# A change to a kernel

A Trainium2 kernel in raw Bass. Each change is traced through the code before it is run; then its result is given, and at the end why.

## The inputs

From the reference program:

~~~python
kernel_name = 'mk_seq_postln_d1_jaxref_r8_e421c1'
~~~

The reference program's inputs, by name, type and shape:

~~~text
L0_attn_x: float32 [4, 256, 512]
L0_attn_wq: float32 [512, 512]
L0_attn_wk: float32 [512, 512]
L0_attn_wv: float32 [512, 512]
L0_attn_wo: float32 [512, 512]
L0_ffn_w_gate: float32 [1376, 512]
L0_ffn_w_up: float32 [1376, 512]
L0_ffn_w_down: float32 [512, 1376]
~~~

## The kernel

This version passes the check below. Parts that the changes do not touch are left out, as marked.

~~~python
import concourse.bass as bass
from concourse import mybir
from contextlib import ExitStack
F32 = mybir.dt.float32
F32R = mybir.dt.float32r
BF16 = mybir.dt.bfloat16
ALU = mybir.AluOpType
ACT = mybir.ActivationFunctionType
P = 128
B, T, C, H, D = 4, 256, 512, 32, 16
INTER = 1376
NI = -(-INTER // P)
NT = T // P
NTT = B * NT
NC = C // P
SW = 3 * P
BIG = 1.0e30
HUGE = 3.0e38
DEEP = 20.0
SLOT = 8 * D
SROWS = 6 * D
QPAIR = 2
OCT = 8
PAIRS = H // QPAIR
OCTS = H // OCT
NP = B * PAIRS
NO = B * OCTS
NQ = NP // 2
MCOLS = 72
MROWS = SROWS + 2 * OCT
Q_AT = (slice(0, 3), slice(3, 6, 2), slice(4, 5))
K_AT = (slice(2, 5), slice(1, 6, 4), slice(0, 1))
PIECE1, PIECE2 = 2, 5
QUARTER = 0.25
TO_HALVES = 2.0 ** 23 - 512
TO_WHOLES = 1024 - QUARTER
FROM_WHOLES = -(2.0 ** 23 + 512)
EPS = 1e-5
HALF = 512
NHALF = B * T // HALF
K_ID = 0
K_MASK = K_ID + P
K_ROT = K_MASK + 2 * P
K_HALF = K_ROT + 4 * NT
NK = K_HALF + 1
LAG_ST, LAG_CUT, LAG_PV, LAG_M = 7, 8, 10, 5
STEPS = NP + LAG_PV - 1
R_PTS = 8
FIRST = ((2, 1, 3), (3, 4, 3), (4, 7, 4), (5, 11, 4))
DENSE = [("proj", m, 0, (0, 1, 4, 5, 0, 1)[m], -1, 0) for m in range(6)] + [("proj", t, 1, 6 + t, -1, 0) for t in range(NT)]
# ... lines 51 to 68 left out
PIECE_STEPS = (2, 3, 6, 10)
HALF0_STEPS = ({5: [0], 6: [1], 7: [2], 8: [3]}, {8: [0], 9: [1], 10: [2], 11: [3]})
HALF1_STEPS = ({}, {0: [0], 1: [1], 2: [2], 3: [3]})
SECOND_Q = (2, 3)
GU_STEPS = (3 * PAIRS - 1, 3 * PAIRS + 4, 3 * PAIRS + 9, 3 * PAIRS + 12)
EARLY = 2
LO_COLS = 256
WARM_SCORES = {PAIRS: 2}
WARM_PV = {3 * PAIRS + 4: 3, 3 * PAIRS + 6: 2}
DOWN = [(t, 0, C) for t in range(NTT - 1)] + [(NTT - 1, 0, C // 2), (NTT - 1, C // 2, C)]
def chunks(item):
    return NC if item[0] in ("proj", "outp", "gate", "up") else 1
def ended(g):
    return [i for i in DENSE if i[5] and i[4] + i[5] - 1 == g]
def split_at(g):
    return [b * OCTS + c for b in range(B) for c in range(OCTS) if (b + 1) * PAIRS + PIECE_STEPS[c] == g]
UNITS = [(0, c, 1) for c in range(NC)] + [(w, c, 2) for w in (1, 2, 3) for c in range(0, NC, 2)]
def layer(nc, xT, x, wqkvo, wgu, wd, consts, out):
    ctx = ExitStack()
    with ctx:
        def sb(name, shape, dt, where=ctx):
            return where.enter_context(nc.sbuf_tensor(name, shape, dt))
        K = sb("K", [P, NK], F32)
        ident = K[:, K_ID:K_ID + P]
        Y03 = sb("Y03", [P, 4 * C], F32)
        XH, XR, XL = [None] * 2, [None] * 2, [None] * 2
# ... lines 95 to 102 left out
        def weights(w):
            return ((WQH[:, 0, :, :], WQL[:, 0, :, :]), (WQH[:, 1, :, :], WQL[:, 1, :, :]), (WVH, WVL), (WOH, WOL))[w]
        def y_tile(t):
            return (Y03, Y47)[t // 4][:, (t % 4) * C:(t % 4 + 1) * C]
        ph1 = ctx.enter_context(ExitStack())
        WQH = sb("WQH", [P, 2, NC, C], F32R, ph1)
        WQL = sb("WQL", [P, 2, NC, C], F32R, ph1)
        WVH = sb("WVH", [P, NC, C], F32R, ph1)
        WVL = sb("WVL", [P, NC, C], F32R, ph1)
# ... lines 112 to 116 left out
        RQ = sb("RQ", [P, 4, C], F32, ph1)
        QS = sb("QS", [P, 2, NT, H // 2 * P], BF16, ph1)
        QT = [sb(f"QT{o}", [P, 2, OCT, T], BF16, ph1) for o in range(OCTS)]
        SM = sb("SM", [P, 3, SW], BF16, ph1)
# ... lines 121 to 124 left out
        ON = sb("ON", [P, NC, T], F32, ph1)
        OH = sb("OH", [P, NC, T], F32R, ph1)
        OL = sb("OL", [P, NC, T], F32R, ph1)
        OTT = sb("OTT", [P, 2, T], F32, ph1)
        OPK = sb("OPK", [P, T], F32, ph1)
        spare = sb("spare", [P, T], F32, ph1)
        PTS = sb("PTS", [P, R_PTS, 2 * T], F32, ph1)
        MT = sb("MT", [P, 2, T], BF16, ph1)
        table = sb("table", [P, 1], F32, ph1)
        V = sb("V", [P, 2, NT, H, 2 * D], F32, ph1)
        WOH = sb("WOH", [P, NC, C], F32R, ph1)
        WOL = sb("WOL", [P, NC, C], F32R, ph1)
        RES = sb("RES", [P, NT, C], F32, ph1)
        MP = sb("MP", [P, 2, NT, MCOLS], BF16, ph1)
        nb = sb("nb", [P, 2, NT, OCT], F32, ph1)
        identb = sb("identb", [P, P], BF16, ph1)
        rden = sb("rden", [P, 2, T // 32], F32, ph1)
        mv = sb("mv", [P, NT, 8], F32, ph1)
# ... lines 143 to 150 left out
        NS = 4
        GH = sb("GH", [P, NS, 2 * NC * P], F32R)
        GL = sb("GL", [P, NS, 2 * NC * P], F32R)
        YH = [sb("YH0", [P, NC, HALF], F32R)]
        YL = [sb("YL0", [P, NC, HALF], F32R)]
# ... lines 156 to 165 left out
        IQ = sb("IQ", [P, NI * B * T], F32R)
        DH = sb("DH", [P, NI, C], F32R)
        DL = sb("DL", [P, NI, C], F32R)
        bank = [ctx.enter_context(nc.psum_tensor(f"bank{i}", [P, 512], F32)) for i in range(4)]
        s_pair = ctx.enter_context(nc.psum_tensor("s_pair", [P, 2, 512], F32))
        st_pair = ctx.enter_context(nc.psum_tensor("st_pair", [P, 2, 512], F32))
        bank += [s_pair[:, 0, :], s_pair[:, 1, :], st_pair[:, 0, :], st_pair[:, 1, :]]
        bAV = bank[2]
        bS = (bank[4], bank[5], bank[3])
        bD, bG, bU = bank[2:4], bank[4:6], bank[6:8]
        bAhead = bank[3]
        def down_bank(j):
            return bank[2 + j % 3]
        names = """w_in0 w_in1 w_in2 w_in3 w_in4 w_in5 w_in6 w_in7 w_in8 w_in9 k_in x_in0 x_in1 x_in2 x_in3 xh0 xl0 xl1 xt_in0 xt_in1 xn_in gu_in0 gu_in1 wd_in0 wd_in1
                   ident pads pads2 v_init w_hi w_lo wo_lo xh xl
                   proj vals t1 rope hi rest mid lo v_sb stk00 stk01 stk02 stk03 stk10 stk11 stk12 stk13 stk20 stk21 stk22 stk23 stk30 stk31 stk32 stk33 sc mx mp0 mp mt_t mt_c mq0 mq1 stt pr cut pv tt rd pk on oh ol yp
                   res ln_dve ln_var ln_rstd y_out yt yh yl
                   gu_hi gu_lo wd_hi wd_lo g_mm u_mm gu_out sil uv f_clip f_abs f_sgn f_whole iq
                   dn o_abs o_sgn o_half o_whole o_cut o_sum z_st z_mv z_var z_rstd z_out stored0 stored1""".split()
        S = {n: ctx.enter_context(nc.semaphore("s_" + n)) for n in names}
        block = ctx.enter_context(nc.Block())
        def wait(eng, name, value):
            if not (isinstance(value, int) and value <= 0):
                eng.wait_ge(S[name], value)
        def pieces(n, half):
            return QS2 if (n, half) == (0, 1) else QS
        def slots(n, m, half, at):
            a, t = divmod(m, NT)
            return pieces(n, half)[:, a, t, :].rearrange("p (h k d) -> p h k d", k=8, d=D)[:, :, at, :]
        def by_block(tile):
            return tile.rearrange("p a (k n) -> p a k n", n=2 * D)
        def normalise_packed(eng):
            r = rden[:, :, :].rearrange("p a (k o) -> p a k o", o=1).broadcast_to((P, 2, T // 32, D))
            return eng.tensor_tensor(OPK[:, :].rearrange("p (k a d) -> p a k d", a=2, d=D), by_block(OTT[:, :, :])[:, :, :, 0:D], r, ALU.mult)
        def max_slots(r):
            return MP[:, r, :, 0:2 * OCT].rearrange("p t (k h) -> p t k h", k=2)
        def rotated(m, half):
            heads = slice(half * (H // 2), (half + 1) * (H // 2))
            return RQ[:, m, :].rearrange("p (h o d) -> p h o d", o=1, d=D)[:, heads, :, :]
        @block.sync
        def _(sp):
            def load_xt(b):
                wait(sp, "proj", (b - 1) * 4)
                wait(sp, "vals", (b - 1) * NT)
                sp.dma_start(XR[b % 2][:, :, :], xT[b].rearrange("(c p) t -> p c t", p=P)).then_inc(S[f"xt_in{b % 2}"], 16)
            def load_xn(b):
                wait(sp, "y_out", b * NT)
                sp.dma_start(RES[:, :, :], x[b].rearrange("(t p) c -> p t c", p=P)).then_inc(S["xn_in"], 16)
            def stacks(k):
                b, o = divmod(k, OCTS)
                wait(sp, "stt", OCT // QPAIR * (k - OCTS) + OCT // QPAIR)
                for a in range(2):
                    for t in range(NT):
                        sp.wait_ge(S["lo"], b * 8 + (o // 2) * 4 + a * NT + t + 1)
                        sp.dma_start_transpose(QT[o][:, a, :, t * P:(t + 1) * P],
                                               pieces(b, o // 2)[:, a, t, (o % 2) * OCT * P:(o % 2 + 1) * OCT * P]).then_inc(S[f"stk{o}{a * NT + t}"], 16)
            def load_gu(i, slot):
                sp.wait_ge(S["proj"], 4 * (B - 1))
                sp.wait_ge(S["vals"], NT * (B - 1))
                wait(sp, "gu_lo", i - 1)
                sp.dma_start(gu_raw[:, slot, :], wgu[bass.ds(i, 1)].rearrange("o p n -> p (o n)")).then_inc(S[f"gu_in{slot}"], 16)
            def load_wd(i, slot):
                wait(sp, "wd_lo", i - 1)
                sp.dma_start(wd_raw[:, slot, :], wd[bass.ds(i, 1)].rearrange("o p n -> p (o n)")).then_inc(S[f"wd_in{slot}"], 16)
# ... lines 230 to 237 left out
            load_xn(0)
            for k in range(NO):
                stacks(k)
                if k == 1:
# ... lines 242 to 276 left out
        def _(pool):
# ... lines 278 to 282 left out
            def split_gu(i, raw, slot):
                pool.wait_ge(S["gu_hi"], i + 1)
                for k in range(2 * NC * P // LO_COLS):
                    cols = slice(k * LO_COLS, (k + 1) * LO_COLS)
                    last = nc.gpsimd.tensor_tensor(GL[:, slot, cols], gu_raw[:, raw, cols], GH[:, slot, cols].bitcast(F32), ALU.subtract)
                last.then_inc(S["gu_lo"], 1)
            def split_wd(i, slot):
                pool.wait_ge(S["wd_hi"], i + 1)
                at = bass.ds(i, 1)
                for k in range(C // LO_COLS):
                    cols = slice(k * LO_COLS, (k + 1) * LO_COLS)
                    last = nc.gpsimd.tensor_tensor(DL[:, at, cols].rearrange("p o n -> p (o n)"), wd_raw[:, slot, cols],
                                                   DH[:, at, cols].rearrange("p o n -> p (o n)").bitcast(F32), ALU.subtract)
                last.then_inc(S["wd_lo"], 1)
            def x_lo(n):
                pool.wait_ge(S["xh"], n)
                for c in range(NC):
                    last = nc.gpsimd.tensor_tensor(XL[n % 2][:, c, :], XR[n % 2][:, c, :], XH[n % 2][:, c, :].bitcast(F32), ALU.subtract)
                last.then_inc(S["xl"], 1)
            def wo_lo(u):
                w, c, n = UNITS[u]
                pool.wait_ge(S["w_hi"], u + 1)
                for k in range(n * C // LO_COLS):
                    at, cols = c + k * LO_COLS // C, slice(k * LO_COLS % C, k * LO_COLS % C + LO_COLS)
                    last = nc.gpsimd.tensor_tensor(WOL[:, at, cols], w_raw[:, w, at, cols], WOH[:, at, cols].bitcast(F32), ALU.subtract)
                last.then_inc(S["wo_lo"], 1)
            def rest(n, half, m):
                pool.wait_ge(S["hi"], n * 8 + half * 4 + m + 1)
                nc.gpsimd.tensor_tensor(rotated(m, half), rotated(m, half), slots(n, m, half, slice(PIECE1, PIECE1 + 1)), ALU.subtract).then_inc(S["rest"], 1)
            def third_piece(n, half, m):
                pool.wait_ge(S["mid"], n * 8 + half * 4 + m + 1)
                at = (Q_AT, K_AT)[m // NT][2]
                nc.gpsimd.tensor_tensor(slots(n, m, half, at), rotated(m, half), slots(n, m, half, slice(PIECE2, PIECE2 + 1)), ALU.subtract).then_inc(S["lo"], 1)
            def rstd(n, t):
                pool.wait_ge(S["ln_var"], n * NT + t + 1)
                nc.gpsimd.tensor_tensor(mv[:, t, 3:4], mv[:, t, 2:3], K[:, K_HALF:K_HALF + 1], ALU.pow).then_inc(S["ln_rstd"], 1)
            def cut(p):
                pool.wait_ge(S["pr"], p + 1)
                r = 2 * p % R_PTS
                own = PTS[:, r:r + 2, :].rearrange("p h (k q) -> p (h k) q", q=T)[:, :, 0:P]
                nc.gpsimd.affine_select(own, own, [[0, 4], [1, P]], ALU.is_ge, zero, base=0, channel_multiplier=-1).then_inc(S["cut"], 1)
            def normalise(o):
                pool.wait_ge(S["rd"], o + 1)
                wait(pool, "on", o)
                normalise_packed(nc.gpsimd).then_inc(S["pk"], 1)
            def chan_lo(o):
                c = o % OCTS
                pool.wait_ge(S["oh"], o + 1)
                nc.gpsimd.tensor_tensor(OL[:, c, :], ON[:, c, :], OH[:, c, :].bitcast(F32), ALU.subtract).then_inc(S["ol"], 1)
            zero = nc.gpsimd.to_reg(0.0)
            pool.wait_ge(S["w_lo"], NC + 2)
            pool.wait_ge(S["pads"], 2)
            fixed = QS[:, :, :, :].rearrange("p a t (h k) -> p (a t) h k", k=P), QS2[:, :, :, :].rearrange("p a t (h k) -> p (a t) h k", k=P)
            nc.gpsimd.tensor_copy(fixed[1][:, :, :, SROWS:P], fixed[0][:, :, :, SROWS:P]).then_inc(S["pads2"], 1)
            rest(0, 0, 0)
            rest(0, 0, 1)
            third_piece(0, 0, 0)
            rest(0, 0, 2)
            third_piece(0, 0, 1)
            rest(0, 0, 3)
            third_piece(0, 0, 2)
            third_piece(0, 0, 3)
            for m in range(2 * NT):
                rest(0, 1, m)
                if m:
                    third_piece(0, 1, m - 1)
            third_piece(0, 1, 3)
            wo_lo(8)
            wo_lo(9)
            for g in range(STEPS):
                b, s = divmod(g, PAIRS)
                if b > 1 and s == 2:
                    rstd(b - 2, 1)
                if LAG_CUT <= g < NP + LAG_CUT:
                    cut(g - LAG_CUT)
                if b < B:
                    for m in HALF1_STEPS[b > 0].get(s, []):
                        rest(b, 1, m)
                        if m:
                            third_piece(b, 1, m - 1)
                        if m == 3:
                            third_piece(b, 1, m)
                if b + 1 < B:
                    for m in HALF0_STEPS[b > 0].get(s, []):
                        rest(b + 1, 0, m)
                        if m:
                            third_piece(b + 1, 0, m - 1)
                    if s == max(HALF0_STEPS[b > 0]):
                        third_piece(b + 1, 0, 3)
                if g > LAG_PV + 2 and (g - LAG_PV - 3) % 4 == 0:
                    normalise((g - LAG_PV - 3) // 4)
                for k in split_at(g):
                    chan_lo(k)
                if b + 2 < B and s == 14:
                    x_lo(b + 2)
                if 0 < b < B and s == PAIRS - 1:
                    rstd(b - 1, 0)
                if g in GU_STEPS:
                    i = GU_STEPS.index(g)
                    split_gu(i, i % 2, i)
            rstd(B - 1, 0)
            rstd(B - 1, 1)
            split_wd(0, 0)
            split_wd(1, 1)
            split_gu(4, 0, 0)
            split_wd(2, 0)
            split_gu(5, 1, 1)
            split_wd(3, 1)
            with pool.Fori(NS, NI - 3, 2) as i:
                for u in range(2):
                    split_gu(i + u + 2, u, u)
                    split_wd(i + u, u)
            split_gu(NI - 1, 0, 0)
            for i in range(NI - 3, NI):
                split_wd(i, i % 2)
            for t in range(NTT):
                pool.wait_ge(S["z_var"], t + 1)
                nc.gpsimd.tensor_tensor(mz[:, t % 2, 3:4], mz[:, t % 2, 2:3], K[:, K_HALF:K_HALF + 1], ALU.pow).then_inc(S["z_rstd"], 1)
        @block.scalar
        def _(act):
            def w_hi(u):
                w, c, n = UNITS[u]
                act.wait_ge(S[f"w_in{u}"], 16)
                nc.scalar.activation(weights(w)[0][:, c:c + n, :], w_raw[:, w, c:c + n, :], ACT.Copy).then_inc(S["w_hi"], 1)
            def x_hi_first(c):
                act.wait_ge(S[f"x_in{c}"], 16)
                nc.scalar.activation(XH[0][:, c, :], XR[0][:, c, :], ACT.Copy).then_inc(S["xh0"], 1)
            def x_hi(n):
                act.wait_ge(S[f"xt_in{n % 2}"], (n + 1) // 2 * 16)
                wait(act, "proj", (n - 1) * 4)
                wait(act, "vals", (n - 1) * NT)
                nc.scalar.activation(XH[n % 2][:, :, :], XR[n % 2][:, :, :], ACT.Copy).then_inc(S["xh"], 1)
            def sine(n, m, at):
                a, t = divmod(m, NT)
                act.wait_ge(S["proj"], n * 4 + m + 1)
                wait(act, "rope", n * 4 + m - 1)
                sin = K[:, K_ROT + 4 * t + 2 * a + 1:K_ROT + 4 * t + 2 * a + 2]
                nc.scalar.activation(T1[:, m % 2, :], bank[at][:, :], ACT.Copy, scale=sin).then_inc(S["t1"], 1)
            def values(n, t, at):
                act.wait_ge(S["vals"], n * NT + t + 1)
                wait(act, "pv", (n - 1) * (H // 4))
                act.wait_ge(S["v_init"], 5)
                nc.scalar.activation(V[:, n % 2, t, :, 0:D], bank[at][:, :].rearrange("p (h d) -> p h d", d=D), ACT.Copy).then_inc(S["v_sb"], 1)
            def first_piece(n, half, m):
                act.wait_ge(S["rope"], n * 4 + m + 1)
                if half or n == 1:
                    for i in range(2) if n else ():
                        act.wait_ge(S[f"stk{i}{m}"], 16 * (n + half))
                else:
                    for i in range(2):
                        wait(act, f"stk{2 + i}{m}", 16 * n)
                if (n, half) == (0, 1):
                    act.wait_ge(S["pads2"], 1)
                at = (Q_AT, K_AT)[m // NT][0]
                nc.scalar.activation(slots(n, m, half, at), rotated(m, half).broadcast_to((P, H // 2, 3, D)), ACT.Copy).then_inc(S["hi"], 1)
            def second_piece(n, half, m):
                act.wait_ge(S["rest"], n * 8 + half * 4 + m + 1)
                at = (Q_AT, K_AT)[m // NT][1]
                nc.scalar.activation(slots(n, m, half, at), rotated(m, half).broadcast_to((P, H // 2, 2, D)), ACT.Copy).then_inc(S["mid"], 1)
            def max_out(g):
                act.wait_ge(S["mt_t"], g + 1)
                wait(act, f"mq{g % 2}", 16 * (g // 2))
                nc.scalar.activation(MT[0:2 * OCT, g % 2, :], bAV[0:2 * OCT, T:2 * T], ACT.Copy).then_inc(S["mt_c"], 1)
            def max_rows(g):
                act.wait_ge(S["mt_c"], g + 1)
                act.dma_start(QT[g % OCTS][SROWS:MROWS, 0, :, :],
                              MT[0:2 * OCT, g % 2, :].rearrange("p (o t) -> p o t", o=1).broadcast_to((2 * OCT, OCT, T))).then_inc(S[f"mq{g % 2}"], 16)
            def exps(p):
                wait(act, "pv", (2 * p - R_PTS) // 4 + 1)
                act.wait_ge(S["stt"], p + 1)
                if p == 0:
                    act.wait_ge(S["wo_lo"], 2)
                r = 2 * p % R_PTS
                nc.scalar.activation(PTS[:, r:r + 2, 0:SW], st_pair[:, :, 0:SW], ACT.Sigmoid, scale=-1.0).then_inc(S["pr"], 1)
            def chan_hi(o):
                n, c = divmod(o, OCTS)
                act.wait_ge(S["on"], o + 1)
                wait(act, "yp", n * NT)
                nc.scalar.activation(OH[:, c, :], ON[:, c, :], ACT.Copy).then_inc(S["oh"], 1)
            def y_hi(t, at):
                half, r = divmod(t, NTT // NHALF)
                act.wait_ge(S["yt"], t + 1)
                act.wait_ge(S["vals"], NT * B)
                nc.scalar.activation(YH[half][:, :, r * P:(r + 1) * P], bank[at][:, :].rearrange("p (c t) -> p c t", c=NC), ACT.Copy).then_inc(S["yh"], 1)
            def evacuate(item):
                kind, n, b, at = item[:4]
                if kind == "proj" and n < 4:
                    sine(b, n, at)
                elif kind == "proj":
                    values(b, n - 4, at)
                elif kind == "yt":
                    y_hi(n, at)
                elif kind == "gate":
                    act.wait_ge(S["g_mm"], n + 1)
                    act.wait_ge(S["lo"], 8 * B)
                    nc.scalar.activation(f_sil[:, n, :], bank[at][:, :], ACT.Copy).then_inc(S["gu_out"], 1)
                elif kind == "up":
                    act.wait_ge(S["u_mm"], n + 1)
                    for i in range(OCTS):
                        for m in range(2 * NT):
                            act.wait_ge(S[f"stk{i}{m}"], 16 * B)
                    nc.scalar.activation(f_v[:, n, :], bank[at][:, :], ACT.Copy).then_inc(S["gu_out"], 1)
            def split_gu(i, raw, slot, used):
                act.wait_ge(S[f"gu_in{raw}"], (i - raw) * 8 + 16)
                if isinstance(i, int) and i < NS:
                    act.wait_ge(S["proj"], 4 * B)
                wait(act, "u_mm", used)
                nc.scalar.activation(GH[:, slot, :], gu_raw[:, raw, :], ACT.Copy).then_inc(S["gu_hi"], 1)
            def split_wd(i, slot):
                act.wait_ge(S[f"wd_in{slot}"], (i - slot) * 8 + 16)
                nc.scalar.activation(DH[:, bass.ds(i, 1), :].rearrange("p o n -> p (o n)"), wd_raw[:, slot, :], ACT.Copy).then_inc(S["wd_hi"], 1)
            for c in range(NC):
                act.dma_start(w_raw[:, 0, c, :], wqkvo[0, c * P:(c + 1) * P]).then_inc(S[f"w_in{c}"], 16)
            for c in range(NC):
                x_hi_first(c)
                w_hi(c)
            w_hi(4)
            w_hi(5)
            act.wait_ge(S["k_in"], 16)
            nc.scalar.activation(identb[:, :], ident, ACT.Copy).then_inc(S["ident"], 1)
            sine(0, 0, DENSE[0][3])
            w_hi(6)
            first_piece(0, 0, 0)
            sine(0, 1, DENSE[1][3])
            w_hi(7)
            first_piece(0, 0, 1)
            sine(0, 2, DENSE[2][3])
            sine(0, 3, DENSE[3][3])
            second_piece(0, 0, 0)
            first_piece(0, 0, 2)
            second_piece(0, 0, 1)
            first_piece(0, 0, 3)
            second_piece(0, 0, 2)
            nc.scalar.activation(table[:, :], ident[:, 0:1], ACT.Sigmoid)
            second_piece(0, 0, 3)
            for t in range(NT):
                values(0, t, t)
            for m in range(2 * NT):
                first_piece(0, 1, m)
                if m:
                    second_piece(0, 1, m - 1)
            second_piece(0, 1, 3)
            sine(1, 0, 6)
            sine(1, 1, 7)
            w_hi(8)
            w_hi(9)
            for g in range(STEPS):
                b, s = divmod(g, PAIRS)
                late = LAG_ST <= g < NP + LAG_ST
                turned = LAG_M <= g <= NP + 1 and (g - LAG_M) % 4 == 0
                if turned:
                    max_out((g - LAG_M) // 4)
                if late:
                    exps(g - LAG_ST)
                if turned:
                    max_rows((g - LAG_M) // 4)
                if b < B:
                    for m in HALF1_STEPS[b > 0].get(s, []):
                        first_piece(b, 1, m)
                        if m:
                            second_piece(b, 1, m - 1)
                        if m == 3:
                            second_piece(b, 1, m)
                if b + 1 < B:
                    for m in HALF0_STEPS[b > 0].get(s, []):
                        first_piece(b + 1, 0, m)
                        if m:
                            second_piece(b + 1, 0, m - 1)
                    if s == max(HALF0_STEPS[b > 0]):
                        second_piece(b + 1, 0, 3)
                if b + 2 < B and s == 13:
                    x_hi(b + 2)
                for k in split_at(g):
                    chan_hi(k)
                for item in ended(g):
                    evacuate(item)
                if g in GU_STEPS:
                    i = GU_STEPS.index(g)
                    split_gu(i, i % 2, i, 0)
            def silu(n, slot):
                src = bG[slot][:, :]
                if isinstance(n, int) and n < EARLY:
                    src = f_sil[:, slot, :]
                elif isinstance(n, int) and n == NS:
                    src = bAhead[:, :]
                act.wait_ge(S["g_mm"], n + 1)
                if isinstance(n, int) and n < EARLY:
                    act.wait_ge(S["gu_out"], 2 * n + 1)
                elif isinstance(n, int) and n < 4:
                    act.wait_ge(S["uv"], n - 1)
                nc.scalar.activation(f_sil[:, slot, :], src, ACT.Silu, scale=1.0 / 128).then_inc(S["sil"], 1)
            def magnitude_and_sign(n):
                act.wait_ge(S["f_clip"], n + 1)
                nc.scalar.activation(f_a[:, :], f_c[:, :], ACT.Abs).then_inc(S["f_abs"], 1)
                nc.scalar.activation(f_s[:, :], f_c[:, :], ACT.Sign).then_inc(S["f_sgn"], 1)
            silu(0, 0)
            silu(1, 1)
            chan_hi(NO - 1)
            magnitude_and_sign(0)
            silu(2, 0)
# ... lines 583 to 619 left out
        def _(dve):
            def w_lo(u):
                w, c, n = UNITS[u]
                dve.wait_ge(S["w_hi"], u + 1)
                c = slice(c, c + n)
                hi, lo = (m[:, c, :] for m in weights(w))
                nc.vector.tensor_tensor(lo, w_raw[:, w, c, :], hi.bitcast(F32), ALU.subtract).then_inc(S["w_lo"], 1)
            def rotate(n, m, at):
                a, t = divmod(m, NT)
                dve.wait_ge(S["t1"], n * 4 + m + 1)
                wait(dve, "lo", (n - 1) * 8 + 4 + m + 1)
                cos = K[:, K_ROT + 4 * t + 2 * a:K_ROT + 4 * t + 2 * a + 1]
                src = bank[at][:, :].rearrange("p (h e d) -> p h e d", e=2, d=D // 2)
                sn = T1[:, m % 2, :].rearrange("p (h e d) -> p h e d", e=2, d=D // 2)
                dst = RQ[:, m, :].rearrange("p (h e d) -> p h e d", e=2, d=D // 2)
                nc.vector.scalar_tensor_tensor(out=dst[:, :, 0, :], in0=src[:, :, 0, :], scalar=cos, in1=sn[:, :, 1, :],
                                               op0=ALU.mult, op1=ALU.subtract)
                nc.vector.scalar_tensor_tensor(out=dst[:, :, 1, :], in0=src[:, :, 1, :], scalar=cos, in1=sn[:, :, 0, :],
                                               op0=ALU.mult, op1=ALU.add).then_inc(S["rope"], 1)
            def maximum(p):
                g, u = divmod(2 * p, OCT)
                if u == 0:
                    wait(dve, "mp", g - 1)
                for half in range(2):
                    dve.wait_ge(S["sc"], 2 * p + half + 1)
                    for t, cols in ((0, slice(0, P)), (1, slice(P, SW))):
                        above = K[:, K_MASK + P:K_MASK + 2 * P] if t == 0 else K[:, K_MASK:K_MASK + 2 * P]
                        last = nc.vector.tensor_tensor_reduce(out=SM[:, (2 * p + half) % 3, cols], in0=bS[(2 * p + half) % 3][:, cols], in1=above, scale=1.0, scalar=HUGE,
                                                              op0=ALU.add, op1=ALU.min, accum_out=nb[:, g % 2, t, u + half:u + half + 1])
                    last.then_inc(S["mx"], 1)
            def max_pieces(g):
                dve.wait_ge(S["mx"], OCT * g + OCT)
                dve.wait_ge(S["pads"], 3)
                wait(dve, "mt_t", g - 1)
                r, slot = g % 2, max_slots(g % 2)
                nc.vector.tensor_scalar(slot[:, :, 0, :], nb[:, r, :, :], -1.0, None, ALU.mult).then_inc(S["mp0"], 1)
                dve.wait_ge(S["mp0"], g + 1)
                nc.vector.scalar_tensor_tensor(out=slot[:, :, 1, :], in0=nb[:, r, :, :], scalar=-1.0, in1=slot[:, :, 0, :],
                                               op0=ALU.mult, op1=ALU.subtract).then_inc(S["mp"], 1)
            def quad_to_tokens(q):
                o, odd = divmod(q, 2)
                dve.wait_ge(S["pv"], q + 1)
                wait(dve, "pk", o)
                if q == 0:
                    for m in range(2 * NT):
                        dve.wait_ge(S[f"stk2{m}"], 16)
                        dve.wait_ge(S[f"stk3{m}"], 16)
                nc.vector.transpose(OTT[:, odd, :], bAV[:, 0:T]).then_inc(S["tt"], 1)
                if odd:
                    dve.wait_ge(S["tt"], q + 1)
                    nc.vector.reciprocal(rden[:, :, :], by_block(OTT[:, :, :])[:, :, :, D]).then_inc(S["rd"], 1)
            def normalise_last():
                dve.wait_ge(S["rd"], NO)
                wait(dve, "on", NO - 1)
                normalise_packed(nc.vector).then_inc(S["pk"], 1)
            def octet_to_channels(o):
                dve.wait_ge(S["pk"], o + 1)
                wait(dve, "ol", o - OCTS + 1)
                nc.vector.transpose(ON[:, o % OCTS, :], OPK[:, :]).then_inc(S["on"], 1)
            def chan_lo_last():
                o, c = NO - 1, OCTS - 1
                dve.wait_ge(S["oh"], o + 1)
                dve.wait_ge(S["ol"], o)
                nc.vector.tensor_tensor(OL[:, c, :], ON[:, c, :], OH[:, c, :].bitcast(F32), ALU.subtract).then_inc(S["ol"], 1)
            def residual(n, t, at):
                dve.wait_ge(S["xn_in"], n * 16 + 16)
                dve.wait_ge(S["yp"], n * NT + t + 1)
                nc.vector.tensor_tensor(RES[:, t, :], bank[at][:, :], RES[:, t, :], ALU.add).then_inc(S["res"], 1)
                dve.wait_ge(S["res"], n * NT + t + 1)
                nc.vector.bn_stats(st[:, t, :], RES[:, t, :]).then_inc(S["ln_dve"], 1)
                dve.wait_ge(S["ln_dve"], n * 2 * NT + 2 * t + 1)
                nc.vector.bn_aggr(mv[:, t, 0:2], st[:, t, :]).then_inc(S["ln_dve"], 1)
                dve.wait_ge(S["ln_dve"], n * 2 * NT + 2 * t + 2)
                nc.vector.tensor_scalar(mv[:, t, 2:3], mv[:, t, 1:2], EPS, None, ALU.add).then_inc(S["ln_var"], 1)
            def layernorm(n, t):
                dve.wait_ge(S["ln_rstd"], n * NT + t + 1)
                nc.vector.tensor_scalar(y_tile(n * NT + t), RES[:, t, :], mv[:, t, 0:1], mv[:, t, 3:4],
                                        ALU.subtract, ALU.mult).then_inc(S["y_out"], 1)
            def y_lo(t, at):
                half, r = divmod(t, NTT // NHALF)
                dve.wait_ge(S["yh"], t + 1)
                nc.vector.tensor_tensor(YL[half][:, :, r * P:(r + 1) * P], bank[at][:, :].rearrange("p (c t) -> p c t", c=NC),
                                        YH[half][:, :, r * P:(r + 1) * P].bitcast(F32), ALU.subtract).then_inc(S["yl"], 1)
            def use(item):
                kind, n, b, at = item[:4]
                if kind == "proj" and n < 4:
                    rotate(b, n, at)
                elif kind == "outp":
                    residual(b, n, at)
                elif kind == "yt":
                    y_lo(n, at)
            strips = QS[:, :, :, :].rearrange("p a t (h k) -> p (a t) h k", k=P)
            nc.vector.memset(strips[:, :, :, SROWS:P], 0.0).then_inc(S["pads"], 1)
            dve.wait_ge(S["pads"], 1)
            own = QS[:, 1, :, :].rearrange("p t (o h k) -> p t o h k", h=OCT, k=P)
            for h in range(OCT):
                nc.vector.memset(own[:, :, :, h, SROWS + h:SROWS + h + OCT + 1:OCT], 1.0)
            nc.vector.memset(strips[:, 0:NT, :, MROWS:MROWS + 1], DEEP)
            nc.vector.memset(strips[:, NT:2 * NT, :, MROWS:MROWS + 1], 1.0).then_inc(S["pads"], 1)
            nc.vector.memset(MP[:, :, :, :], 0.0).then_inc(S["pads"], 1)
            for c in range(NC):
                dve.wait_ge(S["xh0"], c + 1)
# ... lines 722 to 736 left out
            for g in range(STEPS):
                b, s = divmod(g, PAIRS)
                if g > LAG_PV and (g - LAG_PV) % 2:
                    quad_to_tokens((g - LAG_PV - 1) // 2)
                if g < NP:
                    maximum(g)
                    if g % 4 == 3:
                        max_pieces(g // 4)
                if b > 1 and s in (1, 3):
                    layernorm(b - 2, s // 2)
                if g >= LAG_PV + 4 and (g - LAG_PV) % 4 == 0:
                    octet_to_channels((g - LAG_PV - 4) // 4)
                if g - 1 in SECOND_Q:
                    rotate(1, SECOND_Q.index(g - 1), 6 + SECOND_Q.index(g - 1))
                for item in ended(g - 1):
                    use(item)
            def silu_up(n, slot, v):
                early = isinstance(n, int) and n < EARLY
                dve.wait_ge(S["sil"], n + 1)
                dve.wait_ge(S["gu_out" if early else "u_mm"], 2 * n + 2 if early else n + 1)
                nc.vector.tensor_tensor(f_v[:, v, :], f_sil[:, slot, :], f_v[:, v, :] if early else bU[slot][:, :], ALU.mult).then_inc(S["uv"], 1)
            def whole(src, halves, wholes, sem, count):
                nc.vector.tensor_scalar(halves, src, -QUARTER, TO_HALVES, ALU.add, ALU.add).then_inc(S[sem], 1)
                dve.wait_ge(S[sem], count + 1)
                nc.vector.tensor_scalar(wholes, halves, TO_WHOLES, FROM_WHOLES, ALU.add, ALU.add).then_inc(S[sem], 1)
                dve.wait_ge(S[sem], count + 2)
            def truncate(n, at, v):
                dve.wait_ge(S["uv"], n + 1)
                nc.vector.tensor_scalar(f_c[:, :], f_v[:, v, :], -128.0, 127.0, ALU.max, ALU.min).then_inc(S["f_clip"], 1)
                dve.wait_ge(S["f_abs"], n + 1)
                whole(f_a[:, :], f_n[:, 0, :], f_n[:, 1, :], "f_whole", n * 2)
                dve.wait_ge(S["f_sgn"], n + 1)
                nc.vector.tensor_tensor(IQ[:, bass.ds(at, HALF)], f_n[:, 1, :], f_s[:, :], ALU.mult).then_inc(S["iq"], 1)
            silu_up(0, 0, 0)
            quad_to_tokens(NQ - 1)
            normalise_last()
            octet_to_channels(NO - 1)
            silu_up(1, 1, 1)
            chan_lo_last()
            truncate(0, 0, 0)
            residual(B - 1, 0, 0)
            residual(B - 1, 1, 1)
            for t in range(NT):
                layernorm(B - 1, t)
            silu_up(2, 0, 2)
            for item in DENSE[-2:]:
                use(item)
            truncate(1, B * T, 1)
            silu_up(3, 1, 3)
            truncate(2, 2 * B * T, 2)
            truncate(3, 3 * B * T, 3)
            for n in range(NS, 2 * NS):
                silu_up(n, n % 2, n % 4)
                truncate(n, (n - NS) * B * T + HALF, n % 4)
            with dve.Fori(NS, NI - 1, 2) as i:
                for u in range(2):
                    for half in range(NHALF):
                        silu_up(NHALF * (i + u) + half, half, 2 * u + half)
                        truncate(NHALF * (i + u) + half, (i + u) * (B * T) + half * HALF, 2 * u + half)
            for half in range(NHALF):
                silu_up(NHALF * (NI - 1) + half, half, half)
                truncate(NHALF * (NI - 1) + half, (NI - 1) * (B * T) + half * HALF, half)
            def second_layernorm(t, parts):
                r = t % 2
                dve.wait_ge(S["z_rstd"], t + 1)
                if t >= 2:
                    dve.wait_ge(S[f"stored{r}"], 16 * (t // 2))
                for first, end in parts:
                    nc.vector.tensor_scalar(o[:, r, first:end], z[:, r, first:end], mz[:, r, 0:1], mz[:, r, 3:4], ALU.subtract, ALU.mult).then_inc(S["z_out"], 1)
            for j, (t, first, end) in enumerate(DOWN):
                r, k, n = j % 2, t % 2, end - first
                halves, wholes, part = d_n[:, r, 0, 0:n], d_n[:, r, 1, 0:n], z[:, k, first:end]
                if 1 <= t < NTT - 1:
                    second_layernorm(t - 1, ((0, C),))
                dve.wait_ge(S["o_abs"], j + 1)
                nc.vector.tensor_scalar(halves, d_a[:, r, 0:n], 128.0, -QUARTER, ALU.min, ALU.add).then_inc(S["o_half"], 1)
                dve.wait_ge(S["o_half"], j + 1)
                nc.vector.tensor_scalar(wholes, halves, TO_HALVES, TO_WHOLES, ALU.add, ALU.add).then_inc(S["o_whole"], 1)
                dve.wait_ge(S["o_whole"], j + 1)
                dve.wait_ge(S["o_sgn"], j + 1)
                nc.vector.scalar_tensor_tensor(out=part, in0=wholes, scalar=FROM_WHOLES, in1=d_s[:, r, 0:n], op0=ALU.add, op1=ALU.mult).then_inc(S["o_cut"], 1)
                dve.wait_ge(S["o_cut"], j + 1)
                nc.vector.scalar_tensor_tensor(out=part, in0=part, scalar=127.0, in1=y_tile(t)[:, first:end], op0=ALU.min, op1=ALU.add).then_inc(S["o_sum"], 1)
                dve.wait_ge(S["o_sum"], j + 1)
                nc.vector.bn_stats(sz[:, k, first * 2 // C, :], part).then_inc(S["z_st"], 1)
                if end == C:
                    dve.wait_ge(S["z_st"], j + 1)
                    nc.vector.bn_aggr(mz[:, k, 0:2], sz[:, k, 0:2 if first else 1, :].rearrange("p a s -> p (a s)")).then_inc(S["z_mv"], 1)
                    dve.wait_ge(S["z_mv"], t + 1)
                    nc.vector.tensor_scalar(mz[:, k, 2:3], mz[:, k, 1:2], EPS, None, ALU.add).then_inc(S["z_var"], 1)
            second_layernorm(NTT - 2, ((0, C),))
            second_layernorm(NTT - 1, ((0, C // 2), (C // 2, C)))
        @block.tensor
        def _(pe):
            def product(dst, c, ah, al, bh, bl):
                nc.tensor.matmul(dst, ah, bh, start=(c == 0), stop=False)
                nc.tensor.matmul(dst, ah, bl, start=False, stop=False)
                return nc.tensor.matmul(dst, al, bh, start=False, stop=(c == NC - 1))
            def wait_read(item):
                name, n, b = item[:3]
                sem, count = {"proj": ("rope", 4 * b + n + 1) if n < 4 else ("v_sb", NT * b + n - 3), "outp": ("res", NT * b + n + 1),
                              "yt": ("yl", n + 1), "gate": ("gu_out", 2 * n + 1), "up": ("gu_out", 2 * n + 2)}[name]
                pe.wait_ge(S[sem], count)
            def bank_free(item):
                before = [i for i in DENSE[:DENSE.index(item)] if i[3] == item[3]]
                if before:
                    wait_read(before[-1])
            def weights_by_y(dst, slot, k, c, half):
                wh, wl = (m[:, slot, :].rearrange("p (k c n) -> p k c n", k=2, c=NC) for m in (GH, GL))
                return product(dst[:, :], c, wh[:, k, c, :], wl[:, k, c, :], YH[half][:, c, :], YL[half][:, c, :])
            def strips(dst, slot, k, which):
                for c in which:
                    last = weights_by_y(dst, slot, k, c, 0)
                return last
            def ahead(cols):
                wh, wl = (m[:, 0, :].rearrange("p (k c n) -> p k c n", k=2, c=NC) for m in (GH, GL))
                for c in range(NC):
                    last = product(bAhead[:, cols], c, wh[:, 0, c, :], wl[:, 0, c, :], YH[1][:, c, cols], YL[1][:, c, cols])
                return last
            def dense(item, c):
                what, n, m, at = item[:4]
                dst = bank[at]
                if c == 0:
                    bank_free(item)
                if what == "proj":
                    w, t = divmod(n, NT)
                    if m == 0:
                        pe.wait_ge(S["xl0"], c + 1)
                    elif c == 0 and m == 1:
                        pe.wait_ge(S["xl1"], 1)
                    elif c == 0:
                        pe.wait_ge(S["xl"], m - 1)
                    pe.wait_ge(S["w_lo"], c + 1 if w == 0 else NC + 2 * (w - 1) + c // 2 + 1)
                    tok = slice(t * P, (t + 1) * P)
                    last = product(dst[:, :], c, XH[m % 2][:, c, tok], XL[m % 2][:, c, tok], weights(w)[0][:, c, :], weights(w)[1][:, c, :])
                    done = "proj" if w < 2 else "vals"
                elif what == "outp":
                    if c == 0:
                        pe.wait_ge(S["wo_lo"], 2)
                    pe.wait_ge(S["ol"], m * OCTS + c + 1)
                    tok = slice(n * P, (n + 1) * P)
                    last = product(dst[:, :], c, OH[:, c, tok], OL[:, c, tok], WOH[:, c, :], WOL[:, c, :])
                    done = "yp"
                elif what in ("gate", "up"):
                    if c == 0:
                        pe.wait_ge(S["gu_lo"], n + 1)
                        pe.wait_ge(S["yl"], NTT // 2)
                    last = weights_by_y(dst, n, what == "up", c, 0)
                    done = "g_mm" if what == "gate" else "u_mm"
                else:
                    pe.wait_ge(S["y_out"], n + 1)
                    for i in range(NC):
                        last = nc.tensor.transpose(dst[:, i * P:(i + 1) * P], y_tile(n)[:, i * P:(i + 1) * P], ident)
                    done = "yt"
                if c == chunks(item) - 1:
                    last.then_inc(S[done], 1)
            def maxima(g):
                pe.wait_ge(S["mp"], g + 1)
                wait(pe, "tt", 2 * g - 2)
                for t in range(NT):
                    last = nc.tensor.matmul(bAV[0:MCOLS, T + t * P:T + (t + 1) * P], MP[:, g % 2, t, :], identb[:, :], start=True, stop=True)
                last.then_inc(S["mt_t"], 1)
            def scores(p):
                b, j = divmod(p, PAIRS)
                o = j // 4
                if p in WARM_SCORES:
                    wait(pe, "mx", 2 * p - 2)
                    keep_warm(WARM_SCORES[p], bS[2 * p % 3][:, 0:T])
                if j % 4 == 0:
                    for m in range(2 * NT):
                        pe.wait_ge(S[f"stk{o}{m}"], 16 * (b + 1))
                for half in range(2):
                    wait(pe, "mx", 2 * p + half - 2)
                    q = QT[o][0:SROWS, 0, (2 * j + half) % OCT, :]
                    k = QT[o][0:SROWS, 1, (2 * j + half) % OCT, :]
                    to = bS[(2 * p + half) % 3]
                    nc.tensor.matmul(to[:, 0:P], q[:, 0:P], k[:, 0:P], start=True, stop=True)
                    nc.tensor.matmul(to[:, P:SW], q[:, P:T], k[:, 0:T], start=True, stop=True).then_inc(S["sc"], 1)
            def shifted(p):
                b, j = divmod(p, PAIRS)
                g = p // 4
                if p == 0:
                    pe.wait_ge(S["rope"], 4 + NT)
                if p % 4 == 0:
                    pe.wait_ge(S[f"mq{g % 2}"], 16 * (g // 2 + 1))
                wait(pe, "pr", p)
                for half in range(2):
                    q = QT[g % OCTS][0:MROWS + 1, 0, (2 * j + half) % OCT, :]
                    k = QT[g % OCTS][0:MROWS + 1, 1, (2 * j + half) % OCT, :]
                    to = st_pair[:, half, :]
                    nc.tensor.matmul(to[:, 0:T], k[:, 0:P], q[:, 0:T], start=True, stop=True)
                    last = nc.tensor.matmul(to[:, T:SW], k[:, P:T], q[:, P:T], start=True, stop=True)
                last.then_inc(S["stt"], 1)
            def pv(q):
                b, g = divmod(q, H // 4)
                wait(pe, "tt", q)
                wait(pe, "mt_c", min((2 * q + LAG_PV - LAG_M) // 4 + 1, NO))
                keep_warm(WARM_PV.get(2 * q + LAG_PV, 0), bAV[:, 0:T])
                pe.wait_ge(S["cut"], 2 * q + 2)
                if g == 0:
                    pe.wait_ge(S["v_sb"], b * NT + NT)
                for key, to, at in ((0, slice(0, T), slice(0, T)), (1, slice(P, T), slice(T, SW))):
                    for r in range(4):
                        probs = PTS[:, (4 * q + r) % R_PTS, at]
                        last = nc.tensor.matmul(bAV[32 * r:32 * r + 32, to], V[:, b % 2, key, 4 * g + r, :], probs,
                                                start=(key == 0), stop=(key == 1))
                last.then_inc(S["pv"], 1)
            def gate(n, i, slot, half, bank):
                pe.wait_ge(S["gu_lo"], i + 1)
                if not (isinstance(n, int) and n < 4):
                    pe.wait_ge(S["sil"], n - 1)
                for c in range(NC):
                    last = weights_by_y(bG[bank], slot, 0, c, half)
                last.then_inc(S["g_mm"], 1)
            def up(n, slot, half, bank):
                if not (isinstance(n, int) and n < 4):
                    pe.wait_ge(S["uv"], n - 1)
                for c in range(NC):
                    last = weights_by_y(bU[bank], slot, 1, c, half)
                last.then_inc(S["u_mm"], 1)
            def keep_warm(n, dst):
                for _ in range(n):
                    nc.tensor.matmul(dst, ident, K[:, K_MASK:K_MASK + T], start=True, stop=True)
            pe.wait_ge(S["v_init"], 1)
            for n in (C, C // 2, C // 2, C // 4):
                nc.tensor.matmul(st_pair[:, 0, 0:n], T1[:, 0, 0:P], T1[:, 0, 0:n], start=True, stop=True)
            for w in range(2):
                for c in range(NC):
                    for item in DENSE[w * NT:(w + 1) * NT]:
                        dense(item, c)
            for item in DENSE[2 * NT:4 * NT]:
                for c in range(NC):
                    dense(item, c)
            pe.wait_ge(S["ident"], 1)
            for at in (2, 3):
                wait_read(DENSE[at])
            last_outp = DENSE[-4:-2]
            for g in range(STEPS):
                if g == 0:
                    keep_warm(2, bAV[:, 0:T])
                if g < NP:
                    scores(g)
                if LAG_M <= g <= NP + 1 and (g - LAG_M) % 4 == 0:
                    maxima((g - LAG_M) // 4)
                if LAG_ST <= g < NP + LAG_ST:
                    shifted(g - LAG_ST)
                for item in DENSE:
                    k, n = g - item[4], item[5]
                    if item[4] >= 0 and 0 <= k < n:
                        for c in range(chunks(item) * k // n, chunks(item) * (k + 1) // n):
                            dense(item, c)
                if g >= LAG_PV and g % 2 == 0:
                    pv((g - LAG_PV) // 2)
                if g in (NP + 1, NP + 2):
                    pe.wait_ge(S["mx"], 2 * NP)
                    pe.wait_ge(S["gu_lo"], 3)
                    last = strips(bG[0], 2, 0, (0, 1) if g == NP + 1 else (2, 3))
                    if g == NP + 2:
                        last.then_inc(S["g_mm"], 1)
                if g == NP + 4:
                    pe.wait_ge(S["gu_lo"], 4)
                    strips(bG[1], 3, 0, (0,))
                if g in (NP + 5, NP + 6):
                    for c in (0, 1):
                        dense(last_outp[g - NP - 5], c)
            for item in last_outp:
                dense(item, 2)
            strips(bG[1], 3, 0, (1, 2, 3)).then_inc(S["g_mm"], 1)
            for item in last_outp:
                dense(item, 3)
            pe.wait_ge(S["pr"], NP)
            strips(bU[0], 2, 1, range(NC)).then_inc(S["u_mm"], 1)
            strips(bU[1], 3, 1, (0, 1, 2))
            dense(DENSE[-2], 0)
            strips(bU[1], 3, 1, (3,)).then_inc(S["u_mm"], 1)
            dense(DENSE[-1], 0)
            pe.wait_ge(S["yl"], NTT - 2)
            ahead(slice(0, HALF // 2))
            pe.wait_ge(S["yl"], NTT)
            for n in range(NS, 2 * NS):
                if n == NS:
                    ahead(slice(HALF // 2, HALF)).then_inc(S["g_mm"], 1)
                else:
                    gate(n, n - NS, n - NS, 1, n % 2)
                up(n, n - NS, 1, n % 2)
            with pe.Fori(NS, NI - 1, 2) as i:
                for u in range(2):
                    for half in range(NHALF):
                        gate(NHALF * (i + u) + half, i + u, u, half, half)
                        up(NHALF * (i + u) + half, u, half, half)
            for half in range(NHALF):
                gate(NHALF * (NI - 1) + half, NI - 1, 0, half, half)
                up(NHALF * (NI - 1) + half, 0, half, half)
            for j, (t, first, end) in enumerate(DOWN):
                wait(pe, "o_sgn", j - 2)
                for i in range(NI):
                    if j == 0 and i == 0:
                        pe.wait_ge(S["wd_lo"], NI - 3)
                        pe.wait_ge(S["iq"], NHALF * (NI - 3))
                    if j == 0 and i >= NI - 3:
                        pe.wait_ge(S["wd_lo"], i + 1)
                        pe.wait_ge(S["iq"], NHALF * i + 1)
                    if j == NTT // NHALF and i == NI - 1:
                        pe.wait_ge(S["iq"], NHALF * NI)
                    a = IQ[:, i * B * T + t * P:i * B * T + (t + 1) * P]
                    to = down_bank(j)[:, 0:end - first]
                    nc.tensor.matmul(to, a, DH[:, i, first:end], start=(i == 0), stop=False)
                    last = nc.tensor.matmul(to, a, DL[:, i, first:end], start=False, stop=(i == NI - 1))
                last.then_inc(S["dn"], 1)
def kernel(**inputs):
    import numpy as np
    import concourse.bacc as bacc
    from concourse.bass_utils import run_bass_kernel_spmd
    def pairs_apart(w):
        return w.reshape(H, D // 2, 2, C).transpose(0, 2, 1, 3).reshape(C, C)
    def padded(w):
        return np.concatenate([w, np.zeros((NI * P - INTER, C), w.dtype)])
# ... lines 1054 to 1071 left out
    for name, v in (("xT", xs.transpose(0, 2, 1)), ("x", xs), ("wqkvo", wqkvo), ("wgu", gu), ("wd", wd), ("consts", k)):
        v = np.ascontiguousarray(v)
        arrays[name] = v
        args.append(nc.dram_tensor(name, v.shape, mybir.dt.from_np(v.dtype), kind="ExternalInput").ap())
    args.append(nc.dram_tensor("out", (B * T, C), F32, kind="ExternalOutput").ap())
# ... lines 1077 to 1080 left out
~~~

## The check

Each version is built for the chip and then run in the instruction-level simulator with its race detector on. The run must end, and the outputs must be finite and agree with the reference within bounds. A version can fail by a data race, a semaphore race, a deadlock, NaN or inf, wrong values, a read of memory that it has not written, or a refusal by the build. The simulator fills memory that was never written with NaN and refuses most reads of bytes that still belong to an earlier tile.

## Change 1, to the kernel above

~~~diff
--- before.py
+++ after.py
@@ -442,7 +442,9 @@
             def max_out(g):
                 act.wait_ge(S["mt_t"], g + 1)
                 wait(act, f"mq{g % 2}", 16 * (g // 2))
-                nc.scalar.activation(MT[0:2 * OCT, g % 2, :], bAV[0:2 * OCT, T:2 * T], ACT.Copy).then_inc(S["mt_c"], 1)
+                if 4 * g + LAG_M - LAG_ST >= 0:
+                    act.wait_ge(S["stt"], 4 * g + LAG_M - LAG_ST + 1)
+                nc.scalar.activation(MT[0:2 * OCT, g % 2, :].rearrange("p (t q) -> p t q", t=NT), st_pair[0:2 * OCT, :, SW:SW + P], ACT.Copy).then_inc(S["mt_c"], 1)
             def max_rows(g):
                 act.wait_ge(S["mt_c"], g + 1)
                 act.dma_start(QT[g % OCTS][SROWS:MROWS, 0, :, :],
@@ -892,9 +894,11 @@
                     last.then_inc(S[done], 1)
             def maxima(g):
                 pe.wait_ge(S["mp"], g + 1)
-                wait(pe, "tt", 2 * g - 2)
+                if g == 0:
+                    pe.wait_ge(S["rope"], 4 + NT)
+                wait(pe, "pr", 4 * g + LAG_M - LAG_ST)
                 for t in range(NT):
-                    last = nc.tensor.matmul(bAV[0:MCOLS, T + t * P:T + (t + 1) * P], MP[:, g % 2, t, :], identb[:, :], start=True, stop=True)
+                    last = nc.tensor.matmul(st_pair[0:MCOLS, t, SW:SW + P], MP[:, g % 2, t, :], identb[:, :], start=True, stop=True)
                 last.then_inc(S["mt_t"], 1)
             def scores(p):
                 b, j = divmod(p, PAIRS)
@@ -920,6 +924,7 @@
                 if p % 4 == 0:
                     pe.wait_ge(S[f"mq{g % 2}"], 16 * (g // 2 + 1))
                 wait(pe, "pr", p)
+                wait(pe, "mt_c", min((p + LAG_ST - 1 - LAG_M) // 4 + 1, NO))
                 for half in range(2):
                     q = QT[g % OCTS][0:MROWS + 1, 0, (2 * j + half) % OCT, :]
                     k = QT[g % OCTS][0:MROWS + 1, 1, (2 * j + half) % OCT, :]
@@ -930,7 +935,6 @@
             def pv(q):
                 b, g = divmod(q, H // 4)
                 wait(pe, "tt", q)
-                wait(pe, "mt_c", min((2 * q + LAG_PV - LAG_M) // 4 + 1, NO))
                 keep_warm(WARM_PV.get(2 * q + LAG_PV, 0), bAV[:, 0:T])
                 pe.wait_ge(S["cut"], 2 * q + 2)
                 if g == 0:
~~~

### Trace

1. The hunks in order.
 - `max_out(g)`: a new wait on `stt`. The source moves from `bAV[0:16, T:2T]` (bank 2) to `st_pair[0:16, :, 384:512]` (banks 6 and 7), and `MT` is viewed as (t q).
 - `maxima(g)`: the `tt` wait goes, a `rope` wait for g == 0 and a `pr` wait arrive, and the target is `st_pair[0:72, t, 384:512]`.
 - `shifted(p)`: a new `mt_c` wait.
 - `pv(q)`: the `mt_c` wait goes.

2. Shapes and legality. SW+P = 384+128 = 512, so each transposed product ends exactly at its bank's end. `MP[:, g%2, t, :]` is [128,72] and `identb` is [128,128], giving [72,128] within one bank. The ACT source is [16,2,128] with partitions on dim 0, and `MT` viewed with t=2 is [16,2,128]. Order t, q equals the old column order t*128+q. `exps` reads both banks in one ACTIVATE in the same form. Shapes fit.

3. Who else owns banks 6 and 7 before the first `maxima`? The preamble warm-up is PE. `DENSE` puts proj (1,0) and (1,1) at 6 and 7; ACT `sine(1,·)` reads them, then DVE `rotate(1,·)` at steps 3 and 4. `maxima(0)` runs at step 5 and waits `rope` ≥ 6, which is `rotate(1,1)`, itself behind `t1`. Both readers are therefore finished. Is step 5 too early for that wait? DVE step 4 needs `scores(4)`, issued on PE before step 5, and `sine` and `lo` for those items precede the loops. No cycle. Part of `DENSE` is left out, so banks of later items are not visible there.

4. Can `maxima(g)` write while ACT reads? It sits at step 4g+5 and waits `pr` ≥ 4g-2, so `exps` 0..4g-3 are complete.
 - g=1, step 9: `pr` ≥ 2; shifted 0 and 1 are the only earlier ones.
 - g=8, step 37: `pr` ≥ 30; shifted(29) is the last earlier one.
 - g=15, step 65: `pr` ≥ 58; shifted(57) is the last.

 The preceding `max_out(g-1)` is complete because shifted(4g-5) waited `mt_c` ≥ g; for g=1 shifted(0) waits `mt_c` ≥ 1. `exps(4g-2)` needs the stt of shifted(4g-2), which PE issues after this `maxima`. The write is bracketed.

5. Can `shifted` write while `max_out(g)` reads the same banks? `max_out(g)` waits `stt` ≥ 4g-1, so shifted(4g-2), which follows `maxima(g)` in the same step, is done. The next is shifted(4g-1), waiting `mt_c` ≥ (4g)//4+1 = g+1.
 - g=0: no `stt` wait, and shifted(0) waits (0+1)//4+1 = 1.
 - g=1: `stt` ≥ 3, shifted(3) waits 2.
 - g=15: `stt` ≥ 59, shifted(59) waits 16; shifted(63) computes 17, clipped by `NO` to 16.

 No PE write to banks 6/7 falls between. `strips(bU...)` waits `pr` ≥ 64, after every `max_out` in ACT order.

6. Does a start flag spoil the maxima? shifted(4g-2) issues start=True in each bank after `maxima(g)`, touching columns 0:384. The Trainium skill's PSUM page says first_mm clears the written bits over the bank and not the data. Columns 384:512 keep their values, and nothing accumulates onto them. `scores` likewise issues a second start=True in a bank before the first result is read. Every product here is a single start/stop, so no partial sum is open.

7. Deadlock? At step 4g+5 PE needs `exps(4g-3)`, from ACT step 4g+4 ahead of its evacuations. shifted(4g-2) needs only `mt_c` ≥ g. ACT then does `max_out(g)`, `exps(4g-2)`, `max_rows(g)`. shifted(4g-1) needs `max_out(g)`, first in ACT's step; shifted(4g), two steps later, needs `mq`. For g=1: PE 9 → ACT 9 → PE 10 → PE 11. ACT evacuations at step 4g+5 come after `max_out(g)`, so they cannot block it. No cycle.

8. What did the removed waits guard? `tt` in `maxima` kept PE off bank 2 while DVE transposed it; `maxima` no longer writes bank 2. `mt_c` in `pv` kept PE off bank 2 during ACT's read; that read is gone. `pv` still waits `tt` ≥ q against DVE's transpose. `MP` reuse stays on `mt_t`, `MT` reuse on `mq`. The `QT` rows written by `max_rows` remain behind older `shifted` reads: `mt_t` follows them on PE, where the TensorE page says matmuls complete in program order.

9. New waits use monotone counters with one incrementing engine each: `stt` PE, `pr` and `mt_c` ACT, `rope` DVE. No ambiguous increment.

10. Forecast: a pass. The riskiest access is ACT's `max_out(g)` read of banks shared with `shifted`; it is closed by `stt` ≥ 4g-1 in front and by the new `mt_c` wait in shifted(4g-1) behind. Remaining doubt lies in the omitted `DENSE` items.

Verdict before the run: it passes the check (chance of passing: 91 in 100).

### Result

The version passed the check. It also gave the right result on a Trainium2 chip.

## Why change 1 passed

A near version failed with a data race:

~~~text
PsumBankConflict: PSUM bank conflict (core 0): PE WRITE(st_pair) and the earlier Activation READ(st_pair) both use PSUM bank 7, partitions 0-31, and nothing orders them: the earlier instruction is Activation instruction #42 and engine PE is only synchronized with Activation instructions through #41.
Prior Instruction I-937 : ACT Activation wait:S[s_rope]>=4 out=[dt.float32@T1_set+512:[[1024, 128], [1, 512]]] in=[dt.float32@st_pair_set+512:[[1024, 128], [1, 512]], 0, dt.float32@K_set+389:[[393, 128], [1, 1]], 0] func=ActivationFunctionType.Copy  update:S[s_t1]++1
[cut]
~~~

From that version to this one:

~~~diff
--- before.py
+++ after.py
@@ -895,4 +895,6 @@
             def maxima(g):
                 pe.wait_ge(S["mp"], g + 1)
+                if g == 0:
+                    pe.wait_ge(S["rope"], 4 + NT)
                 wait(pe, "pr", 4 * g + LAG_M - LAG_ST)
                 for t in range(NT):
@@ -923,5 +925,5 @@
                     pe.wait_ge(S[f"mq{g % 2}"], 16 * (g // 2 + 1))
                 wait(pe, "pr", p)
-                wait(pe, "mt_c", (p + LAG_ST - 1 - LAG_M) // 4 + 1)
+                wait(pe, "mt_c", min((p + LAG_ST - 1 - LAG_M) // 4 + 1, NO))
                 for half in range(2):
                     q = QT[g % OCTS][0:MROWS + 1, 0, (2 * j + half) % OCT, :]
~~~

The easiest place to break is the first `maxima(0)`, at step 5. Its new target, `st_pair[0:MCOLS, t, SW:SW + P]`, lies in banks 6 and 7, where the projections with b = 1 were put by `("proj", t, 1, 6 + t, -1, 0)`. `sine(1, 0, 6)` and `sine(1, 1, 7)` read those banks on ACT, and `rotate(1, ...)` reads them on DVE.

At g = 0 the `pr` wait has value -2, so `wait` drops it, and `mp` does not stand for those reads. `pe.wait_ge(S["rope"], 4 + NT)` closes this: `rope` at 6 means `rotate(1, 1)` is done, and that waited `t1` ≥ 6.

The near version lacked that wait. It also lacked the clip by `NO`, without which `shifted(63)` would wait for `mt_c` at 17 while only 16 increments come; that is a separate fault and not the one reported. Its message names Activation instruction #42, waiting `s_rope`>=4 and writing `T1_set+512` from `st_pair_set+512`, which is `sine(1, 1, 7)`. The PE write is not printed, but `shifted(0)` waits `rope` at 6 in both versions and the repair adds its wait in `maxima(0)`, so the unordered write is that of `maxima(0)`. The read takes all 512 columns of bank 7, so it overlaps columns 384:512, which `maxima(0)` writes; the message itself names only the bank and partitions 0-31. The PSUM page's bank × quadrant rule, by which PE-write with ACT-read collides even on disjoint columns, agrees; the near version on a chip is not run.

Later trips hold by `pr` ≥ 4g-2 before `maxima(g)`, `stt` ≥ 4g-1 before `max_out(g)` and `mt_c` ≥ g+1 in `shifted(4g-1)`.

The trace in hindsight. The forecast was right. Step 3 decided the start: it found the earlier ACT and DVE readers of banks 6 and 7 and closed them with `rope` ≥ 6, the very wait whose lack the near version's message shows. Steps 4 and 5 closed the later trips; their values recount correctly (`pr` 2, 30, 58; `stt` 59; `mt_c` 17 clipped to 16). 

Step 3's closing remark and step 10 left the omitted `DENSE` items open. The simulator pass settles that no race was reported with them there; the chip run shows a right result, for that run.

To carry over. When a matmul target moves into spare columns of another PSUM bank, list every earlier reader of that bank, start-up users included, and check the first trip separately, where a loop wait with a non-positive count is dropped.
